# A change to a kernel

A Trainium2 kernel in raw Bass for eight cores. Each change is traced through the code before it is run; then its result is given, and at the end why.

## The inputs

From the reference program:

~~~python
kernel_name = 'mk_conv_preact_d1_conv_nchw384_be76ce'
_drawn_inputs = setup_inputs
def setup_inputs(seed: int = 0):
    np.random.seed(seed)
    _w = jnp.asarray
    def _rec_inputs():
        import jax
        import jax.numpy as jnp
        _gk = jax.random.key(seed)
        x = -4.65e-05 + 0.9999 * jax.random.normal(jax.random.fold_in(_gk, 1), (2, 384, 256, 256), jnp.float32)
        return x
    x = _rec_inputs()
    def _L0_conv_setup():
        import jax, jax.numpy as jnp
        import numpy as np
        B, DIM, H, W = (2, 384, 256, 256)
        HID = DIM * 1
        P = 8
        key = jax.random.key(seed)
        k0, k1, k2, k3, k4 = jax.random.split(key, 5)
        x = jax.random.normal(k0, (B, DIM, H, W), jnp.float32)
        fft_filter = jax.random.normal(k1, (HID, P, P // 2 + 1), jnp.float32)
        w_in = jax.random.normal(k2, (HID, DIM), jnp.float32) * (1.0 / np.sqrt(DIM))
        w_dw = jax.random.normal(k3, (HID, 1, 3, 3), jnp.float32) * (1.0 / 3.0)
        w_out = jax.random.normal(k4, (DIM, HID // 2), jnp.float32) * (1.0 / np.sqrt(HID // 2))
        return {'x': x, 'fft_filter': fft_filter, 'w_in': w_in, 'w_dw': w_dw, 'w_out': w_out}
    _L0_conv_all = _L0_conv_setup()
    _L0_conv_in = {k: v for k, v in _L0_conv_all.items() if k in ('fft_filter', 'w_in', 'w_dw', 'w_out', )}
    del _L0_conv_all
    return {
        "x": x,
        "L0_conv_fft_filter": _L0_conv_in["fft_filter"],
        "L0_conv_w_in": _L0_conv_in["w_in"],
        "L0_conv_w_dw": _L0_conv_in["w_dw"],
        "L0_conv_w_out": _L0_conv_in["w_out"],
    }
def setup_inputs(seed=0):
    import zlib
    import numpy as np
    out = dict(_drawn_inputs(seed))
    spreads = {}
    factors = {}
    for name, (base, spread) in spreads.items():
        noise = np.random.default_rng([zlib.crc32(name.encode()), seed]).standard_normal(out[name].shape)
        drawn = base * np.exp(spread * noise) if base else spread * noise
        out[name] = jnp.asarray(drawn.astype(out[name].dtype))
    for name, factor in factors.items():
        out[name] = (out[name] * factor).astype(out[name].dtype)
    return out
~~~

## The kernel

This version passes the check below. Parts that the changes do not touch are left out, as marked.

~~~python
from contextlib import ExitStack
import concourse.bass as bass
from concourse import mybir
F32 = mybir.dt.float32
F32R = mybir.dt.float32r
ALU = mybir.AluOpType
ACT = mybir.ActivationFunctionType
P = 128
EDGE = 8
NB, CH, H, W = 2, 384, 256, 256
CORES = 8
SIDE = H // 2
KT = CH // P
GROUPS = 32
CPG = CH // GROUPS
EPS = 1e-5
SR = 2 * EDGE
OWN = SIDE // SR
STRIPS = OWN + 1
TW = SIDE + 2
NPAIR = 4
PARTS = SIDE // (NPAIR * EDGE)
GROUPS_X = OWN * PARTS + 2
PC = NPAIR * EDGE
MOST = NPAIR + 1
UNIT = 2
XRING = 6
STRIP_PAIRS = PARTS * NPAIR + 1
PAIRS = OWN * STRIP_PAIRS + 2 * NPAIR + 1
UNITS = -(-PAIRS // UNIT)
AHEAD = 3
BXRING = AHEAD + 2
TFRING = 2 * NPAIR + 1
F_BANKS, M_BANKS, O_BANKS = 3, 2, 3
EARLY = 16
BN = 512
CHUNK = 2048
NCHUNK = H * W // CHUNK
IN_PIECES = KT * NCHUNK - 2
RING = 6
HID2 = CH // 2
LO = HID2 - P
def has_more(g):
    return g % PARTS == PARTS - 1 or g == GROUPS_X - 1
def pairs_of(g):
    first = g // PARTS * STRIP_PAIRS + g % PARTS * NPAIR
    return range(first, first + NPAIR + has_more(g)) if g < GROUPS_X else range(0)
def part_of(n):
    S, q = n // STRIP_PAIRS, n % STRIP_PAIRS
    p = min(q // NPAIR, (1 if S == OWN else PARTS - 1))
    return S * PARTS + p, q - p * NPAIR
FIRST_COLS = 3 * PC // 2
WINDOWS = ([(0, 1, SR - 1, 0, FIRST_COLS), (0, 1, SR - 1, FIRST_COLS, SIDE - FIRST_COLS)]
           + [(S, 0, SR, 0, SIDE) for S in range(1, OWN - 1)]
           + [(OWN - 1, 0, SR // 2, 0, SIDE), (OWN - 1, SR // 2, SR // 2, 0, SIDE), (OWN, 0, 1, 0, SIDE)])
NW = len(WINDOWS)
TENSOR_WINDOWS = (NW - 3, NW - 2)
SUMMED_AFTER = {(NW - 3, 1): NW - 3, (NW - 3, PARTS - 1): NW - 2}
PRODUCT_LATER = {0: 1, **{w: 4 for w in range(2, NW - 3)}, NW - 3: 5}
OUT_FROM = {1: 0, 2: 2, 3: 6}
def win_strip(w):
    return WINDOWS[w][0]
def win_first(w):
    return WINDOWS[w][1]
def win_rows(w):
    return WINDOWS[w][2]
def area(w):
    _, r0, nr, c0, nc = WINDOWS[w]
    return slice(r0, r0 + nr), slice(c0, c0 + nc)
def chunks(w):
    _, r0, nr, _, cols = WINDOWS[w]
    per = 512 // cols
    return [(max(r, r0), min(r + per, r0 + nr)) for r in range(r0 // per * per, r0 + nr, per)]
def out_products(w, p):
    if not 0 <= w < NW:
        return []
    every = [(m, n) for m in range(KT) for n in range(len(chunks(w)))]
    if p == 0:
        return []
    first, last = (len(every) * OUT_FROM.get(v, 12) // 12 for v in (p, p + 1))
    return every[first:last]
def products_before(w, p=0):
    return sum(KT * len(chunks(v)) for v in range(w)) + sum(len(out_products(w, v)) for v in range(p))
def there_before(w):
    def meet(v):
        return all(a.start < b.stop and b.start < a.stop for a, b in zip(area(v), area(w)))
    return max([v + 1 for v in range(w) if meet(v)], default=0)
def half_rows(w, h):
    mid = win_rows(w) // 2
    return slice(0, mid) if h == 0 else slice(mid, win_rows(w))
def bank_jobs(S, p):
    g = S * PARTS + p
    inverses = [("t", S, p, k) for k in range(KT)] if g < GROUPS_X else []
    inverses += [("right", S)] if g < GROUPS_X and has_more(g) else []
    outs = [("y", S - 1, m, c) for m, c in out_products(S - 1, p)]
    slots = [[] for _ in range(MOST)]
    if len(pairs_of(g + 1)) < NPAIR:
        slots[1], slots[3] = inverses, outs
        return slots
    last = len(pairs_of(g + 1)) - 1
    for i, name in enumerate(inverses):
        slots[min(i, 2) if S else 1].append(name)
    for i, name in enumerate(outs):
        slots[max(0, last - (len(outs) - 1 - i))].append(name)
    return slots
COLUMNS = {"t": 4 * 3, "right": 5, "y": 20}
PAIR_COLUMNS = 40
def tensor_share(S, p, i):
    work, until = 0, 0
    for v in range(PARTS):
        pairs = pairs_of(S * PARTS + v + 1)
        for n in range(len(pairs)):
            work += PAIR_COLUMNS
            if (v, n) == (p, i):
                until = work
            work += sum(COLUMNS[job[0]] for job in bank_jobs(S, v)[n])
        if (v, len(pairs)) == (p, i):
            until = work
    return until / work
def _bank_uses():
    use, n = {}, 0
    for S in range(NW + 1):
        for p in range(PARTS):
            names = sum(bank_jobs(S, p), [])
            if (S, p) in SUMMED_AFTER:
                w = SUMMED_AFTER[S, p]
                names += [("taps", w, c) for c in range(len(chunks(w)))]
            for name in names:
                use[name] = n
                n += 1
    return use
USE = _bank_uses()
DMA_TAPS = (((0, 1), (0, -1)), (), ((0, 1), (0, -1)))
TMPS = 2
def dma_taps(tile, w):
    return DMA_TAPS[tile] if 2 <= w < NW - 3 else ()
def dma_taps_before(tile, w):
    return sum(len(dma_taps(tile, v)) for v in range(w))
def dma_order(w):
    return [(k, i) for k in (2, 1, 0) for i in range(len(dma_taps(k, w)))]
PRODUCTS = [(w, k, i) for w in range(NW) for k, i in dma_order(w)]
def vector_taps(tile, w):
    if tile == 1 and w in TENSOR_WINDOWS:
        return 0
    return (8 if tile else 9) - len(dma_taps(tile, w))
def centers_before(tile, w):
    return w - (sum(v < w for v in TENSOR_WINDOWS) if tile == 1 else 0)
def taps_before(tile, w):
    return sum(vector_taps(tile, v) for v in range(w))
def conv_kernel(nc, x_all, x_px, x_own, w_in, w_out, w_dw, filt, dft, dft_t, select, group_mean, diag, out):
    with ExitStack() as ctx:
        def sb(name, shape, dt=F32):
            return ctx.enter_context(nc.sbuf_tensor(name, shape, dt))
        def sem(name):
            return ctx.enter_context(nc.semaphore(name))
        t_buf = sb("t_buf", [P, 2, KT, SR + 2, TW])
        acc = sb("acc", [P, KT, SR, SIDE])
        y = sb("y", [P, KT, SR, SIDE])
        xt = sb("xt", [P, XRING, UNIT, CH])
        bx_hi = sb("bx_hi", [P, BXRING, CH], F32R)
        bx_lo = sb("bx_lo", [P, BXRING, CH], F32R)
        tmp = sb("tmp", [P, TMPS, SR, SIDE])
        g1_hi = sb("g1_hi", [P, SR, SIDE], F32R)
        g1_lo = sb("g1_lo", [P, SR, SIDE], F32R)
        g2 = sb("g2", [P, SR, SIDE], F32R)
        pool_s = sb("pool_s", [P, 2])
        tf = sb("tf", [P, TFRING, CH])
# ... lines 168 to 192 left out
        ps = ctx.enter_context(nc.psum_tensor("ps", [P, 8, 512], F32))
# ... lines 194 to 217 left out
        emptied = sem("emptied")
        halo_ready = sem("halo_ready")
# ... lines 220 to 225 left out
        tap = [sem(f"tap{k}") for k in range(KT)]
        gelu_ready = sem("gelu_ready")
        g_ready = sem("g_ready")
        g1_ready = sem("g1_ready")
        g2_ready = sem("g2_ready")
        w_done = sem("w_done")
        res_in = [sem(f"res_in{m}") for m in range(KT)]
        stored = [sem(f"stored{m}") for m in range(KT)]
        late_res_in = [sem(f"late_res_in{m}") for m in range(KT)]
        late_x_in = sem("late_x_in")
        late_stored = sem("late_stored")
        def wait(eng, s, value):
            if value > 0:
                eng.wait_ge(s, value)
        def t_whole(S):
            return USE["right", S] + 1
        def dw_ops(w, k):
            strip, r0, nr, c0, cols = WINDOWS[w]
            dst = acc[:, k, r0:r0 + nr, c0:c0 + cols]
            centers, by_dmas, others = [], [], []
            for di in (-1, 0, 1):
                for dj in (-1, 0, 1):
                    if k == 1 and w in TENSOR_WINDOWS:
                        continue
                    op = (dst, t_buf[:, strip % 2, k, r0 + 1 + di:r0 + 1 + di + nr, c0 + 1 + dj:c0 + 1 + dj + cols],
                          taps[:, k, (di + 1) * 3 + dj + 1:(di + 1) * 3 + dj + 2])
                    by_dma = (di, dj) in dma_taps(k, w)
                    (centers if (di, dj) == (0, 0) else by_dmas if by_dma else others).append(op)
            return centers, by_dmas, others
        def tap_diag(tap):
            return xt[:].rearrange("p u q c -> p (u q c)")[:, tap * P:(tap + 1) * P]
        def tmp_rows(w, use):
            return tmp[:, use % TMPS, area(w)[0]]
        def gelu2(w):
            rows, cols = area(w)
            if w == 0:
                return tmp[P - LO:P, 0, rows, cols]
            return t_buf[P - LO:P, win_strip(w) % 2, 2, rows, 1 + cols.start:1 + cols.stop]
        def t_there(w):
            return USE["t", 0, 1, KT - 1] + 1 if w == 0 else t_whole(win_strip(w))
        y_last = xt[:, XRING - 1, UNIT - 1].rearrange("p (m c) -> p m c", m=KT)
        def y_of(w, m):
            rows, cols = area(w)
            return y_last[:, m:m + 1] if w == NW - 1 else y[:, m, rows, cols]
        def own(x, w, m):
            first, cols = win_strip(w) * SR - 1 + win_first(w), area(w)[1]
            return x[m, :, first:first + win_rows(w), cols]
        def bank(use):
            return ps[:, F_BANKS + M_BANKS + use % O_BANKS]
        def dft_bank(n):
            return ps[:, n % F_BANKS, 0:CH]
        def mix_bank(n):
            return ps[:, F_BANKS + n % M_BANKS, 0:CH]
        def t_bank(S, p, k):
            cols = PC if S < OWN else 2 * PC
            rows = SR if S < OWN else 1
            return bank(USE["t", S, p, k])[:, 0:rows * cols].rearrange("p (r c) -> p r c", c=cols)
        block = ctx.enter_context(nc.Block())
        @block.sync
        def _(sp):
            for dst, src in ((wi[:], w_in.rearrange("(k p) o -> p k o", p=P)),
                             (gmean_s, group_mean),
                             (wo_raw[:, 0], w_out[0:P]),
# ... lines 289 to 292 left out
                             (taps[:], w_dw.rearrange("(k p) o -> p k o", p=P))):
                sp.dma_start(dst, src).then_inc(set_in, 16)
            def load(u):
                if u >= UNITS:
                    return
                if u >= XRING:
                    sp.wait_ge(b_done, (u - XRING + 1) * UNIT)
                pairs = min(UNIT, PAIRS - u * UNIT)
                sp.dma_start(xt[:, u % XRING, 0:pairs].rearrange("p q c -> p (q c)"), x_px[u, :, 0:pairs * CH]
                             ).then_inc(xt_in[u % XRING], 16)
            def store(w, m):
                if not 0 <= w < NW:
                    return
                if w >= NW - 2:
                    sp.wait_ge(emptied, USE["y", w, m, len(chunks(w)) - 1] + 1)
                elif w == NW - 3:
                    sp.wait_ge(late_res_in[m], 16)
                else:
                    sp.wait_ge(res_in[m], (w + 1) * 16)
                sp.dma_start(own(out, w, m), y_of(w, m)).then_inc(stored[m] if w < NW - 3 else late_stored, 16)
            def load_late_x():
                for m in range(KT):
                    sp.wait_ge(stored[m], (NW - 3) * 16)
                sp.wait_ge(b_done, PAIRS)
                for w in (NW - 2, NW - 1):
                    for m in range(KT):
                        sp.dma_start(y_of(w, m), own(x_own, w, m)).then_inc(late_x_in, 16)
            for n in range(KT * NCHUNK):
                if n == KT * NCHUNK - EARLY:
                    for u in range(2):
                        load(u)
                wait(sp, chunk_used, n - RING + 1)
                if n < IN_PIECES:
                    sp.dma_start(ring[:, n % RING],
                                 x_all[n // NCHUNK, n % NCHUNK]).then_inc(chunk_in[n % RING], 16)
                    continue
                for i in range(CHUNK // BN):
                    piece = slice(i * BN, (i + 1) * BN)
                    sp.dma_start(ring[:, n % RING, piece], x_all[n // NCHUNK, n % NCHUNK, :, piece]
                                 ).then_inc(piece_in[n - IN_PIECES][i], 16)
            for u in range(2, XRING):
                load(u)
            u = XRING
            for S in range(NW + 1):
                for p in range(PARTS):
                    pairs = pairs_of(S * PARTS + p + 1)
                    while u < UNITS and pairs and (u - XRING + 1) * UNIT <= pairs[-1] + 1 + AHEAD:
                        load(u)
                        u += 1
                    if p < 2:
                        store(S - 2, p + 1)
                        if (S, p) == (NW - 2, 1):
                            load_late_x()
                    elif p == 2:
                        store(S - 1, 0)
            store(NW - 1, 1)
            store(NW - 1, 2)
            for m in range(KT):
                sp.wait_ge(stored[m], (NW - 3) * 16)
            sp.wait_ge(late_stored, 3 * KT * 16)
        @block.gpsimd
        def _(pool):
            nc.gpsimd.memset(wo2_lo[0:P - LO].bitcast(F32), 0.0).then_inc(wo2_padded, 1)
            pool.wait_ge(stat_ready, KT)
            nc.gpsimd.memset(t_buf[:, :, :, :, 0:1], 0.0).then_inc(zeroed, 1)
            nc.gpsimd.memset(t_buf[:, 0, :, 1, 1:TW], 0.0).then_inc(zeroed, 1)
            nc.gpsimd.memset(pool_s[:], 0.0).then_inc(pool_step, 1)
            def add_x(w, m):
                if not 0 <= w < NW - 2:
                    return
                pool.wait_ge(emptied, USE["y", w, m, len(chunks(w)) - 1] + 1)
                pool.dma_start(y_of(w, m), own(x_own, w, m), accum_op=ALU.add
                               ).then_inc(res_in[m] if w < NW - 3 else late_res_in[m], 16)
            def add_tap(w, n):
# ... lines 367 to 371 left out
                else:
                    pool.wait_ge(tap[k], taps_before(k, w + 1))
                use = PRODUCTS.index((w, k, i))
                pool.wait_ge(pool_step, use + 1)
# ... lines 376 to 387 left out
        def _(pe):
            pe.wait_ge(set_in, 176)
            nc.tensor.matmul(ps[:, 7, 0:CH], sel_s, filt_s, start=True, stop=True).then_inc(filter_made, 1)
            def group_sum(n, bank):
                pe.wait_ge(gs, (1, 6)[n])
                nc.tensor.matmul(ps[:, bank, 0:1], gmean_s, gst[:, (0, 3)[n]:(1, 4)[n]],
                                 start=True, stop=True).then_inc(gp, 1)
            def mean_share(bank):
                pe.wait_ge(gs, 13)
                for k in range(KT):
                    for c in range(KT):
                        mm = nc.tensor.matmul(ps[:, bank, k:k + 1], wi[:, c, k * P:(k + 1) * P], gst[:, 11:12],
                                              start=(c == 0), stop=(c == KT - 1))
                mm.then_inc(gp, 1)
            def forward(n):
                if n >= PAIRS:
                    return
                u, q = divmod(n, UNIT)
                if q == 0:
                    pe.wait_ge(xt_in[u % XRING], (u // XRING + 1) * 16)
                wait(pe, lo_ready, n - F_BANKS + 1)
                for k in range(KT):
                    mm = nc.tensor.matmul(dft_bank(n)[:, k * P:(k + 1) * P],
                                          xt[:, u % XRING, q, k * P:(k + 1) * P], dft_s[:],
                                          start=(k == 0), stop=(k == KT - 1))
                mm.then_inc(b_done, 1)
            def rest(n):
                if n >= PAIRS:
                    return
                if n == 0:
                    pe.wait_ge(diag_ready, 1)
                pe.wait_ge(bx_ready, n + 1)
                nc.tensor.matmul(dft_bank(n), minus_one[:], bx_hi[:, n % BXRING], start=False, stop=True,
                                 skip_group_check=True).then_inc(rest_done, 1)
            def mix(n):
                pe.wait_ge(lo_ready, n + 1)
                wait(pe, tf_ready, n - M_BANKS + 1)
                for k in range(KT):
                    hi = bx_hi[:, n % BXRING, k * P:(k + 1) * P]
                    lo = bx_lo[:, n % BXRING, k * P:(k + 1) * P]
                    if n == 0:
                        pe.wait_ge(wi_split, 2 * (k + 1))
                    nc.tensor.matmul(mix_bank(n), hi, wi_hi[:, k], start=(k == 0), stop=False)
                    nc.tensor.matmul(mix_bank(n), hi, wi_lo[:, k], start=False, stop=False)
                    mm = nc.tensor.matmul(mix_bank(n), lo, wi_hi[:, k], start=False, stop=(k == KT - 1))
                mm.then_inc(a_done, 1)
            def through_mixing(n):
                forward(n + AHEAD)
                mix(n)
                rest(n + AHEAD - 1)
            by_patch = dftt_s[:].rearrange("f (a r c) -> f a r c", a=2, c=EDGE)
            def inverse(S, p, k):
# ... lines 440 to 446 left out
                use = USE["t", S, p, k]
                wait(pe, emptied, use - O_BANKS + 1)
                for q in range(NPAIR):
                    o = t_bank(S, p, k)
# ... lines 451 to 459 left out
            def inverse_right(S):
                use = USE["right", S]
                pairs = pairs_of(min((S + 1) * PARTS, GROUPS_X) - 1)
                wait(pe, emptied, use - O_BANKS + 1)
                px = (by_patch[:, 0, 0, 0:2] if S == OWN
                      else dftt_s[:].rearrange("f (r c) -> f r c", c=EDGE)[:, :, 0])
                for k in range(KT):
                    mm = nc.tensor.matmul(bank(use)[:, k * SR:k * SR + px.shape[1]],
                                          tf[:, pairs[NPAIR] % TFRING, k * P:(k + 1) * P], px,
                                          start=True, stop=True)
                mm.then_inc(d_done, 1)
            def outward(w, m, n):
                if (m, n) == (0, 0):
                    pe.wait_ge(g1_ready, (w + 1) * 2)
                    pe.wait_ge(g2_ready, (w + 1) * 2)
                use = USE["y", w, m, n]
                wait(pe, emptied, use - O_BANKS + 1)
                r0, r1 = chunks(w)[n]
                cols = area(w)[1]
# ... lines 479 to 487 left out
            def bank_job(name, *which):
                {"t": inverse, "right": inverse_right, "y": outward}[name](*which)
            def sum_taps(w):
                pe.wait_ge(diag_made, 9)
                pe.wait_ge(emptied, t_there(w))
                pe.wait_ge(halo_ready, win_strip(w) * KT)
                for n, (r0, r1) in enumerate(chunks(w)):
                    use = USE["taps", w, n]
                    wait(pe, emptied, use - O_BANKS + 1)
                    o = bank(use).rearrange("p (r c) -> p r c", c=SIDE)
                    for tap in range(9):
# ... lines 499 to 525 left out
        def _(act):
            def evacuate_forward(n):
                if n >= PAIRS:
                    return
                act.wait_ge(b_done, n + 1)
                wait(act, a_done, n - BXRING + 1)
                nc.scalar.activation(bx_hi[:, n % BXRING], dft_bank(n), ACT.Identity).then_inc(bx_ready, 1)
            def evacuate_rest(n):
                if n >= PAIRS:
                    return
                act.wait_ge(rest_done, n + 1)
                nc.scalar.activation(bx_lo[:, n % BXRING], dft_bank(n), ACT.Identity).then_inc(lo_ready, 1)
            def buffer_free(S, k):
                if S >= 2:
                    w = S - 1
                    act.wait_ge(tap[k], taps_before(k, w + 1))
                    if k == 2:
                        act.wait_ge(g_ready, w * 2 + 1)
            def evacuate_inverse(S, p, k):
                done = KT * (S * PARTS + p) + S
                rows, cols = (1, 2 * PC) if S == OWN else (SR, PC)
                act.wait_ge(d_done, done + k + 1)
                if p == 0:
                    buffer_free(S, k)
                nc.scalar.activation(t_buf[:, S % 2, k, 2:2 + rows, 1 + p * cols:1 + (p + 1) * cols],
                                     t_bank(S, p, k), ACT.Identity, bias=beta[:, k:k + 1]).then_inc(emptied, 1)
            def evacuate_right(S):
                act.wait_ge(d_done, KT * min((S + 1) * PARTS, GROUPS_X) + S + 1)
                rows = 1 if S == OWN else SR
                for k in range(KT):
                    last = nc.scalar.activation(t_buf[:, S % 2, k, 2:2 + rows, TW - 1],
                                                bank(USE["right", S])[:, k * SR:k * SR + rows],
                                                ACT.Identity, bias=beta[:, k:k + 1])
                last.then_inc(emptied, 1)
            def evacuate_out(w, m, n):
                if w >= NW - 2:
                    return
                act.wait_ge(w_done, products_before(w) + m * len(chunks(w)) + n + 1)
                if n == 0:
                    wait(act, stored[m], there_before(w) * 16)
                r0, r1 = chunks(w)[n]
                dst = y_of(w, m)[:, r0 - win_first(w):r1 - win_first(w)]
                c = dst.shape[2]
                nc.scalar.activation(dst, bank(USE["y", w, m, n])[:, 0:(r1 - r0) * c
                                                                  ].rearrange("p (r c) -> p r c", c=c),
                                     ACT.Identity).then_inc(emptied, 1)
            def evacuate(name, *which):
                {"t": evacuate_inverse, "right": evacuate_right, "y": evacuate_out}[name](*which)
            def halo(S, k):
                if not 1 <= S < STRIPS:
                    return
                act.wait_ge(emptied, t_whole(S - 1))
                buffer_free(S, k)
                nc.scalar.activation(t_buf[:, S % 2, k, 0:2], t_buf[:, (S - 1) % 2, k, SR:SR + 2],
                                     ACT.Identity).then_inc(halo_ready, 1)
            def make_diag():
                act.wait_ge(b_done, PAIRS)
                for n in range(9):
                    nc.scalar.activation(tap_diag(n), minus_one[:].bitcast(F32), ACT.Copy,
                                         scale=taps[:, 1, n:n + 1]).then_inc(diag_made, 1)
            def evacuate_taps(w, n):
                act.wait_ge(summed, TENSOR_WINDOWS.index(w) * len(chunks(w)) + n + 1)
                if n == 0:
                    act.wait_ge(g1_ready, there_before(w) * 2)
                r0, r1 = chunks(w)[n]
                nc.scalar.activation(acc[:, 1, r0:r1], bank(USE["taps", w, n]).rearrange("p (r c) -> p r c", c=SIDE),
                                     ACT.Copy, scale=-1.0).then_inc(emptied, 1)
            def center(w, k, h):
                if not 0 <= w < NW:
                    return
                if h == 0:
                    act.wait_ge(emptied, t_there(w))
                    wait(act, halo_ready, win_strip(w) * KT)
                    wait(act, g1_ready if k == 1 else g2_ready, there_before(w) * 2)
                dst, src, weight = dw_ops(w, k)[0][0]
                rows = half_rows(w, h)
                if rows.stop > rows.start:
                    ins = nc.scalar.activation(dst[:, rows], src[:, rows], ACT.Copy, scale=weight)
                if h == 1:
                    ins.then_inc(center_ready[k], 1)
            def product(w, n, h):
                if n >= len(dma_order(w)):
                    return
                k, i = dma_order(w)[n]
                use = PRODUCTS.index((w, k, i))
                if h == 0 and use >= TMPS:
                    w_was, k_was, i_was = PRODUCTS[use - TMPS]
                    act.wait_ge(tap_in[k_was], (dma_taps_before(k_was, w_was) + i_was + 1) * 16)
                _, src, weight = dw_ops(w, k)[1][i]
                rows = half_rows(w, h)
                ins = nc.scalar.activation(tmp_rows(w, use)[:, rows], src[:, rows], ACT.Copy, scale=weight)
                if h == 1:
                    ins.then_inc(tmp_ready, 1)
            def gelu(w, k, h):
                if not 0 <= w < NW:
                    return
                if h == 0:
                    if dma_taps(k, w):
                        act.wait_ge(tap_in[k], dma_taps_before(k, w + 1) * 16)
                    else:
                        act.wait_ge(tap[k], taps_before(k, w + 1))
                src = (acc[:, 0] if k == 0 else acc[0:LO, 2])[:, *area(w)]
                dst = src if k == 0 else gelu2(w)
                rows = half_rows(w, h)
                if rows.stop > rows.start:
                    ins = nc.scalar.activation(dst[:, rows], src[:, rows], ACT.Gelu)
                if h == 1:
                    ins.then_inc(gelu_ready, 1)
            def leading_part(w, k, h):
                if not 0 <= w < NW:
                    return
                if h == 0:
                    act.wait_ge(g_ready, w * 2 + (2 if k == 1 else 1))
                    wait(act, w_done, products_before(there_before(w)))
                half = slice(0, P) if k == 1 else slice(P - LO, P)
                rows = slice(win_first(w) + half_rows(w, h).start, win_first(w) + half_rows(w, h).stop)
                at = half, rows, area(w)[1]
                if rows.stop > rows.start:
                    ins = nc.scalar.activation((g1_hi if k == 1 else g2)[at], acc[:, k][at], ACT.Identity)
                if h == 1:
                    ins.then_inc(g1_ready if k == 1 else g2_ready, 1)
            for n in range(AHEAD):
                evacuate_forward(n)
                if n < AHEAD - 1:
                    evacuate_rest(n)
            act.wait_ge(gs, 7)
            nc.scalar.activation(gst[:, 5:6], gst[:, 4:5], ACT.Sqrt).then_inc(ga, 1)
            act.wait_ge(zeroed, 2)
            for n in pairs_of(0):
                evacuate_forward(n + AHEAD)
                evacuate_rest(n + AHEAD - 1)
            act.wait_ge(beta_ready, 1)
            for S in range(NW + 1):
                w = S
                def halves(task, *which):
                    return [lambda h=h: task(*which, h) for h in range(2)]
                def whole(task, *which):
                    return [lambda: task(*which)]
                l1, l2 = halves(leading_part, w - 1, 1), halves(leading_part, w, 2)
                c1, c2 = halves(center, w, 1), halves(center, w, 2)
                if w in TENSOR_WINDOWS:
                    c1 = [lambda n=n, w=w: evacuate_taps(w, n) for n in range(len(chunks(w)))]
                m = [halves(product, w, n) for n in range(sum(len(t) for t in DMA_TAPS))] if w < NW else []
                before = halves(gelu, w - 1, 0) if w - 1 in PRODUCT_LATER and w > 1 else []
                g0, g2nd = halves(gelu, w, 0), halves(gelu, w, 2)
                h0, h1, h2 = (whole(halo, S, k) for k in range(KT))
                if w == 0:
                    between = (
                        MOST * ([],),
                        ([], [], c2[:1], c2[1:], []),
                        (c1[:1], c1[1:], [], [], []),
                        ([], [], g2nd[:1], g2nd[1:], []),
                    )
                elif w == NW:
                    between = ((l1, [], [], [], []),) + (PARTS - 1) * (MOST * ([],),)
                elif w == NW - 3:
                    between = (
                        (c2, before[:1], before[1:], [], [make_diag]),
                        (l1, [], h0 + h1 + h2, [], c1[:1] + g0 + g2nd + c1[1:]),
                        MOST * ([],),
                        ([], [], [], [], l2),
                    )
                elif w == NW - 2:
                    c1_last, c2_last = halves(center, NW - 1, 1), halves(center, NW - 1, 2)
                    between = (
                        (c2, l1, c2_last, c1_last, []),
                        (g0, c1[:1] + g2nd + c1[1:], [], [], []),
                        (l2, [], [], [], []),
                        (halves(leading_part, w, 1), [], [], [], []),
                    )
                elif w == NW - 1:
                    between = (
                        MOST * ([],),
                        MOST * ([],),
                        (g2nd, g0, [], [], []),
                        ([], [], [], [], l2),
                    )
                elif w == 1:
                    before = halves(leading_part, 0, 2) + halves(gelu, 0, 0)
                    between = (
                        (before + l1[:1], l1[1:], c2[:1], c2[1:], []),
                        (c1[:1], c1[1:], [], [], []),
                        ([], [], h0, h1, h2),
                        (g2nd[:1], g2nd[1:], g0[:1], g0[1:], l2),
                    )
                elif w == 2:
                    between = (
                        (l1[:1], l1[1:], c2[:1], c2[1:], m[0]),
                        (m[1][:1], m[1][1:], c1[:1], c1[1:], []),
                        ([], [], m[2][:1], m[2][1:], []),
                        (m[3][:1], m[3][1:], g2nd[:1] + h0, g2nd[1:] + h1 + h2, l2),
                    )
                else:
                    between = (
                        (c2, m[0], before[:1], before[1:], []),
                        (l1[:1], l1[1:], c1[:1], c1[1:], []),
                        (m[1][:1], m[1][1:], m[2][:1], m[2][1:], []),
                        (m[3][:1], m[3][1:], g2nd[:1] + h0, g2nd[1:] + h1 + h2, l2),
                    )
                for p in range(PARTS):
                    pairs = pairs_of(S * PARTS + p + 1)
                    for i in range(MOST):
                        if i < len(pairs):
                            evacuate_forward(pairs[i] + AHEAD)
                        for task in between[p][i]:
                            task()
                        if i < len(pairs):
                            evacuate_rest(pairs[i] + AHEAD - 1)
                        for job in bank_jobs(S, p)[i]:
                            evacuate(*job)
        @block.vector
        def _(dve):
            dve.wait_ge(set_in, 176)
# ... lines 739 to 742 left out
            for k, (hi, lo) in enumerate(((wo1_hi, wo1_lo), (wo2_hi, wo2_lo))):
                rows = slice(P - LO if k else 0, P)
                nc.vector.tensor_tensor(lo[rows], wo_raw[rows, k], hi[rows].bitcast(F32),
                                        ALU.subtract).then_inc(wo_split, 1)
# ... lines 747 to 766 left out
            def link(ins):
                done[0] += 1
                ins.then_inc(gs, 1)
                dve.wait_ge(gs, done[0])
# ... lines 771 to 781 left out
            link(nc.vector.reciprocal(v[6], v[5]))
            link(nc.vector.tensor_tensor(v[7], v[6], v[6], ALU.mult))
            link(nc.vector.tensor_tensor(v[8], v[7], v[4], ALU.mult))
            link(nc.vector.tensor_scalar(v[7], v[8], -0.5, 1.5, ALU.mult, ALU.add))
            link(nc.vector.tensor_tensor(v[10], v[6], v[7], ALU.mult))
            for k in range(KT):
                nc.vector.tensor_scalar(wi_hi[:, k], wi[:, k], v[10], None, ALU.mult).then_inc(wi_split, 1)
                dve.wait_ge(wi_split, 2 * k + 1)
                nc.vector.scalar_tensor_tensor(wi_lo[:, k], wi[:, k], v[10], wi_hi[:, k].bitcast(F32),
                                               ALU.mult, ALU.subtract).then_inc(wi_split, 1)
            link(nc.vector.tensor_tensor(v[11], v[9], v[10], ALU.mult))
            dve.wait_ge(zeroed, 2)
            dve.wait_ge(fil_ready, 1)
            def filtered(n):
                dve.wait_ge(a_done, n + 1)
                if n >= TFRING:
                    g = part_of(n - TFRING)[0]
                    dve.wait_ge(d_done, (g + 1) * KT + g // PARTS + has_more(g))
                nc.vector.tensor_tensor(tf[:, n % TFRING], mix_bank(n), fil[:], ALU.mult).then_inc(tf_ready, 1)
            def window(w):
                def first(op):
                    dst, src, weight = op
                    dve.wait_ge(emptied, t_there(w))
                    wait(dve, halo_ready, win_strip(w) * KT)
                    wait(dve, g_ready, there_before(w) * 2)
                    nc.vector.tensor_scalar(dst, src, weight, None, ALU.mult).then_inc(tap[0], 1)
                def other(k, n, op):
                    dst, src, weight = op
                    if n == 0:
                        dve.wait_ge(center_ready[k], centers_before(k, w + 1))
                    wait(dve, tap[k], taps_before(k, w) + n)
                    nc.vector.scalar_tensor_tensor(dst, src, weight, dst, ALU.mult, ALU.add).then_inc(tap[k], 1)
                def product(k):
                    second = 2 if w in TENSOR_WINDOWS else 0
                    dve.wait_ge(gelu_ready, w * 2 + (2 if k == second else 1))
                    if k == 0:
                        if w in TENSOR_WINDOWS:
                            dve.wait_ge(emptied, USE["taps", w, len(chunks(w)) - 1] + 1)
                        else:
                            dve.wait_ge(tap[1], taps_before(1, w + 1))
                        a = acc[:, 1, *area(w)]
                        nc.vector.tensor_tensor(a, a, acc[:, 0, *area(w)], ALU.mult).then_inc(g_ready, 1)
                    else:
                        a = acc[P - LO:P, 2, *area(w)]
                        nc.vector.tensor_tensor(a, a, gelu2(w), ALU.mult).then_inc(g_ready, 1)
                todo = []
                for k in range(KT):
                    centers, _, others = dw_ops(w, k)
                    steps = [lambda o=centers[0]: first(o)] if k == 0 else []
                    n0 = len(steps)
                    steps += [lambda k=k, n=n, o=o, n0=n0: other(k, n + n0, o) for n, o in enumerate(others)]
                    todo.append(steps)
                a, b, c = todo
                if 2 <= w < NW - 2:
                    return c + a + b[:-2], b[-2:], [lambda: product(2), lambda: product(0)]
                ops = a[:-2]
                for n in range(2):
                    ops += a[len(a) - 2 + n:len(a) - 1 + n] + c[n:n + 1]
                c = c[2:]
                ops += c[:-3]
                for n in range(3):
                    ops += c[len(c) - 3 + n:][:1] + b[n:n + 1]
                b = b[3:]
                return ops, b, [lambda: product(2), lambda: product(0)]
            def rest_of_g(w, k):
                dve.wait_ge(g1_ready if k == 1 else g2_ready, w * 2 + 1)
                wait(dve, w_done, products_before(there_before(w)))
                if k == 1:
                    nc.vector.tensor_tensor(g1_lo[:, *area(w)], acc[:, 1, *area(w)],
                                            g1_hi[:, *area(w)].bitcast(F32), ALU.subtract).then_inc(g1_ready, 1)
                else:
                    nc.vector.tensor_tensor(g2[0:LO, *area(w)], acc[P - LO:P, 2, *area(w)],
                                            g2[P - LO:P, *area(w)].bitcast(F32), ALU.subtract).then_inc(g2_ready, 1)
            def plus_x(w, i):
                m, n = divmod(i, len(chunks(w)))
                use = USE["y", w, m, n]
                if i == 0:
                    dve.wait_ge(late_x_in, 2 * KT * 16)
                dve.wait_ge(emptied, use)
                dve.wait_ge(w_done, products_before(w) + i + 1)
                r0, r1 = chunks(w)[n]
                y_rows = y_of(w, m)[:, r0 - win_first(w):r1 - win_first(w)]
                nc.vector.tensor_tensor(y_rows, bank(use)[:, 0:(r1 - r0) * SIDE].rearrange("p (r c) -> p r c", c=SIDE),
                                        y_rows, ALU.add).then_inc(emptied, 1)
            for n in pairs_of(0):
                filtered(n)
            dve.wait_ge(gp, 3)
            nc.vector.tensor_tensor(beta[:], ps[:, 6, 0:KT], taps[:, :, 9], ALU.mult).then_inc(beta_ready, 1)
            for S in range(NW + 1):
                w = S
# ... lines 872 to 917 left out
    rows = np.arange(EDGE)
# ... lines 919 to 948 left out
def kernel(x, L0_conv_fft_filter, L0_conv_w_in, L0_conv_w_dw, L0_conv_w_out):
# ... lines 950 to 991 left out
    args = [nc.dram_tensor(f"in_{n}", maps[0][n].shape, mybir.dt.from_np(maps[0][n].dtype),
                           kind="ExternalInput").ap() for n in names]
    out = nc.dram_tensor("out", (KT, P, SIDE, SIDE), F32, kind="ExternalOutput").ap()
# ... lines 995 to 1006 left out
~~~

## The check

Each version is built for the chip and then run in the instruction-level simulator with its race detector on. The run must end, and the outputs must be finite and agree with the reference within bounds. A version can fail by a data race, a semaphore race, a deadlock, NaN or inf, wrong values, a read of memory that it has not written, or a refusal by the build. The simulator fills memory that was never written with NaN and refuses most reads of bytes that still belong to an earlier tile.

## Change 1, to the kernel above

~~~diff
--- before.py
+++ after.py
@@ -57,7 +57,7 @@
 TENSOR_WINDOWS = (NW - 3, NW - 2)
 SUMMED_AFTER = {(NW - 3, 1): NW - 3, (NW - 3, PARTS - 1): NW - 2}
 PRODUCT_LATER = {0: 1, **{w: 4 for w in range(2, NW - 3)}, NW - 3: 5}
-OUT_FROM = {1: 0, 2: 2, 3: 6}
+OUT_FROM = {1: 0, 2: 3, 3: 7}
 def win_strip(w):
     return WINDOWS[w][0]
 def win_first(w):
@@ -97,7 +97,7 @@
     if len(pairs_of(g + 1)) < NPAIR:
         slots[1], slots[3] = inverses, outs
         return slots
-    last = len(pairs_of(g + 1)) - 1
+    last = NPAIR - 1
     for i, name in enumerate(inverses):
         slots[min(i, 2) if S else 1].append(name)
     for i, name in enumerate(outs):
@@ -139,12 +139,14 @@
 def dma_order(w):
     return [(k, i) for k in (2, 1, 0) for i in range(len(dma_taps(k, w)))]
 PRODUCTS = [(w, k, i) for w in range(NW) for k, i in dma_order(w)]
+def vector_first(w):
+    return 2 if 2 <= w < NW - 3 else 0
 def vector_taps(tile, w):
     if tile == 1 and w in TENSOR_WINDOWS:
         return 0
-    return (8 if tile else 9) - len(dma_taps(tile, w))
+    return (9 if tile == vector_first(w) else 8) - len(dma_taps(tile, w))
 def centers_before(tile, w):
-    return w - (sum(v < w for v in TENSOR_WINDOWS) if tile == 1 else 0)
+    return sum(tile != vector_first(v) and not (tile == 1 and v in TENSOR_WINDOWS) for v in range(w))
 def taps_before(tile, w):
     return sum(vector_taps(tile, v) for v in range(w))
 def conv_kernel(nc, x_all, x_px, x_own, w_in, w_out, w_dw, filt, dft, dft_t, select, group_mean, diag, out):
@@ -265,8 +267,12 @@
             return USE["t", 0, 1, KT - 1] + 1 if w == 0 else t_whole(win_strip(w))
         y_last = xt[:, XRING - 1, UNIT - 1].rearrange("p (m c) -> p m c", m=KT)
         def y_of(w, m):
+            if w == NW - 1:
+                return y_last[:, m:m + 1]
             rows, cols = area(w)
-            return y_last[:, m:m + 1] if w == NW - 1 else y[:, m, rows, cols]
+            if w == NW - 2:
+                return tmp[:, m // 2, SR // 2 * (m % 2):SR // 2 * (m % 2 + 1)]
+            return y[:, m, rows, cols]
         def own(x, w, m):
             first, cols = win_strip(w) * SR - 1 + win_first(w), area(w)[1]
             return x[m, :, first:first + win_rows(w), cols]
@@ -311,8 +317,7 @@
                     sp.wait_ge(res_in[m], (w + 1) * 16)
                 sp.dma_start(own(out, w, m), y_of(w, m)).then_inc(stored[m] if w < NW - 3 else late_stored, 16)
             def load_late_x():
-                for m in range(KT):
-                    sp.wait_ge(stored[m], (NW - 3) * 16)
+                sp.wait_ge(gelu_ready, (NW - 3) * 2)
                 sp.wait_ge(b_done, PAIRS)
                 for w in (NW - 2, NW - 1):
                     for m in range(KT):
@@ -341,7 +346,7 @@
                         u += 1
                     if p < 2:
                         store(S - 2, p + 1)
-                        if (S, p) == (NW - 2, 1):
+                        if (S, p) == (NW - 3, 1):
                             load_late_x()
                     elif p == 2:
                         store(S - 1, 0)
@@ -596,7 +601,7 @@
                 if h == 0:
                     act.wait_ge(emptied, t_there(w))
                     wait(act, halo_ready, win_strip(w) * KT)
-                    wait(act, g1_ready if k == 1 else g2_ready, there_before(w) * 2)
+                    wait(act, (g_ready, g1_ready, g2_ready)[k], there_before(w) * 2)
                 dst, src, weight = dw_ops(w, k)[0][0]
                 rows = half_rows(w, h)
                 if rows.stop > rows.start:
@@ -608,6 +613,9 @@
                     return
                 k, i = dma_order(w)[n]
                 use = PRODUCTS.index((w, k, i))
+                if h == 0 and n == 0:
+                    act.wait_ge(emptied, t_there(w))
+                    wait(act, halo_ready, win_strip(w) * KT)
                 if h == 0 and use >= TMPS:
                     w_was, k_was, i_was = PRODUCTS[use - TMPS]
                     act.wait_ge(tap_in[k_was], (dma_taps_before(k_was, w_was) + i_was + 1) * 16)
@@ -662,7 +670,7 @@
                 def whole(task, *which):
                     return [lambda: task(*which)]
                 l1, l2 = halves(leading_part, w - 1, 1), halves(leading_part, w, 2)
-                c1, c2 = halves(center, w, 1), halves(center, w, 2)
+                c0, c1, c2 = (halves(center, w, k) for k in range(KT))
                 if w in TENSOR_WINDOWS:
                     c1 = [lambda n=n, w=w: evacuate_taps(w, n) for n in range(len(chunks(w)))]
                 m = [halves(product, w, n) for n in range(sum(len(t) for t in DMA_TAPS))] if w < NW else []
@@ -710,17 +718,17 @@
                     )
                 elif w == 2:
                     between = (
-                        (l1[:1], l1[1:], c2[:1], c2[1:], m[0]),
-                        (m[1][:1], m[1][1:], c1[:1], c1[1:], []),
-                        ([], [], m[2][:1], m[2][1:], []),
-                        (m[3][:1], m[3][1:], g2nd[:1] + h0, g2nd[1:] + h1 + h2, l2),
+                        (l1[:1], l1[1:], m[0][:1], m[0][1:], []),
+                        (c0[:1], c0[1:], m[1][:1], m[1][1:], []),
+                        (c1, m[2], m[3][:1], m[3][1:], []),
+                        (g2nd[:1], g2nd[1:], h0 + h1, h2, l2),
                     )
                 else:
                     between = (
-                        (c2, m[0], before[:1], before[1:], []),
-                        (l1[:1], l1[1:], c1[:1], c1[1:], []),
-                        (m[1][:1], m[1][1:], m[2][:1], m[2][1:], []),
-                        (m[3][:1], m[3][1:], g2nd[:1] + h0, g2nd[1:] + h1 + h2, l2),
+                        (m[0], before[:1], before[1:], m[1][:1], []),
+                        (l1[:1], l1[1:], c0, m[1][1:], []),
+                        (c1, m[2], m[3][:1], m[3][1:], []),
+                        (g2nd[:1], g2nd[1:], h0 + h1, h2, l2),
                     )
                 for p in range(PARTS):
                     pairs = pairs_of(S * PARTS + p + 1)
@@ -799,15 +807,15 @@
                     dve.wait_ge(d_done, (g + 1) * KT + g // PARTS + has_more(g))
                 nc.vector.tensor_tensor(tf[:, n % TFRING], mix_bank(n), fil[:], ALU.mult).then_inc(tf_ready, 1)
             def window(w):
-                def first(op):
+                def first(k, op):
                     dst, src, weight = op
                     dve.wait_ge(emptied, t_there(w))
                     wait(dve, halo_ready, win_strip(w) * KT)
-                    wait(dve, g_ready, there_before(w) * 2)
-                    nc.vector.tensor_scalar(dst, src, weight, None, ALU.mult).then_inc(tap[0], 1)
+                    wait(dve, g_ready if k == 0 else g2_ready, there_before(w) * 2)
+                    nc.vector.tensor_scalar(dst, src, weight, None, ALU.mult).then_inc(tap[k], 1)
                 def other(k, n, op):
                     dst, src, weight = op
-                    if n == 0:
+                    if n == 0 and k != vector_first(w):
                         dve.wait_ge(center_ready[k], centers_before(k, w + 1))
                     wait(dve, tap[k], taps_before(k, w) + n)
                     nc.vector.scalar_tensor_tensor(dst, src, weight, dst, ALU.mult, ALU.add).then_inc(tap[k], 1)
@@ -827,7 +835,7 @@
                 todo = []
                 for k in range(KT):
                     centers, _, others = dw_ops(w, k)
-                    steps = [lambda o=centers[0]: first(o)] if k == 0 else []
+                    steps = [lambda k=k, o=centers[0]: first(k, o)] if k == vector_first(w) else []
                     n0 = len(steps)
                     steps += [lambda k=k, n=n, o=o, n0=n0: other(k, n + n0, o) for n, o in enumerate(others)]
                     todo.append(steps)
~~~

### Trace

1. The diff in order.
 - `OUT_FROM` splits a window's output products 3/4/5 over parts 1 to 3. `last = NPAIR - 1` ends them in slot 3.
 - `vector_first` gives tile 2's centre to the vector engine for windows 2..7. `vector_taps` and `centers_before` follow it.
 - `y_of(9, m)` now lies in `tmp`.
 - `load_late_x` waits on `gelu_ready` and moves to (S,p) = (8,1).
 - `center` gains a `g_ready` wait for k = 0, and `product` gains two waits.
 - The `between` tables for w = 2 and w = 3..7 are reordered with c0 in place of c2.
 - `first` takes k, `other` skips the centre wait for the `vector_first` tile, and `todo` follows.

2. Constants. SIDE = 128, SR = 16, OWN = 8, PARTS = 4, NW = 11, TENSOR_WINDOWS = (8, 9), PAIRS = 145, UNITS = 73. Windows 2..7 cover strips 1..6, windows 8 and 9 strip 7, window 10 strip 8.

3. Are all products still emitted once, in one order? A full window has 12: bounds 0,3,7,12. Window 0 has 6: 0,1,3,6. Window 1 has 9: 0,2,5,9. Window 10 has 3: 0,0,1,3. Each range meets the next. For part 1 the slots are 1,2,3; for part 2, 0..3; for part 3, 0,0,1,2,3. `USE`, the tensor engine's jobs and `evacuate` all come from `bank_jobs`, so bank numbers and `emptied` values move together. `l2` at part 3, slot 4 waits for `products_before(w)`, and the last product sits in slot 3, ahead of it.

4. Do the tap counts match the instructions? For w = 2..7, tile 2 has `first` plus 6 `other` = 7 = 9-2; tile 0 has 6 = 8-2; tile 1 has 8. For tile 0, `n0 = 0`, so n = 0 waits `center_ready[0] >= centers_before(0, w+1)`: 1 at w = 2, 6 at w = 7. Tile 2 at w = 8 wants 3: centres were made at windows 0, 1 and 8. The tables emit c0 only at S = 2..7 and c2 no longer there. `center_ready`'s declaration is left out, so whether it has an entry 0 cannot be read; it is indexed by k like `tap`.

5. Is `first(2, ...)` ordered with readers of `acc[:, 2]`? It waits `g2_ready >= 2w`, hence both `leading_part(w-1, 2)` and `rest_of_g(w-1, 2)` are done. Could the vector engine wait on its own later `rest_of_g`? Before, `other(2, 0)` needed `center_ready[2]`, whose centre waited on the same `g2_ready >= 2w`. The vector engine's order already had to satisfy that, so no new cycle comes from this wait.

6. Is the scalar engine's write of `acc[:, 0]` ordered? `center(w, 0)` waits `g_ready >= 2w`, that is both products of window w-1, of which `product(0)` is the last reader of that tile. For w = 2 the value is 4, through `there_before(2) = 2`. The accumulating taps of w-1 finished before `gelu(w-1, 0)` through `tap_in`. At S = 3..7 `gelu(w-1, 0)` is issued in part 0 and c0 in part 1, so c0's wait does not need a later scalar instruction. This closes.

7. With c2 removed, which waits vanish from the scalar queue? They were `emptied`, `halo_ready` and `g2_ready`. The first two are restored in `product` for n = 0. The third also protected `tmp[0]` at w = 2: `gelu2(0)` lies in `tmp[P-LO:P, 0]` and the vector engine reads it in `product(2)` of window 0, while product uses 0 and 1 have no `tap_in` wait. In the new table `l1` runs in slots 0 and 1 before `m[0]`; `leading_part(1, 1)` waits `g_ready >= 1*2+2 = 4`, so window 0's read is complete.

8. Ring of `tmp` in a middle window, w = 5. `m[0]` is use 12 and waits for use 10, (4, 0, 0). `m[1]` waits for (4, 0, 1). `m[2]` waits for (5, 2, 0) and so for all seven tile 2 taps, the first seven window ops on the vector queue; it now stands in part 2, slot 1 instead of slots 2 and 3. The order m[0], m[1], m[2], m[3] is kept. `gelu(5, 2)` waits all its `tap_in`, before it overwrites `t_buf` tile 2 rows 0..15. The halo reads rows 16 and 17, so its new place does not meet them.

9. `tmp` as window 9's output. m = 0, 1, 2 get plane 0 rows 0:8, plane 0 rows 8:16 and plane 1 rows 0:8: disjoint, shape [128, 8, 128], equal to `own(x_own, 9, m)`. The last product is of window 7. `gelu_ready >= 16` counts two gelus per window; the sixteenth in queue order is `gelu(7, 0)` at S = 8, part 0, before window 8's. Both gelus of window 7 wait their full `tap_in`, so every read of `tmp` has landed. `plus_x` waits 96 on `late_x_in` before reading, and its operands are one PSUM and one SBUF input. The dropped `stored` wait guarded `y`, which window 9 no longer uses.

10. Can the earlier `load_late_x` block the sync queue? At S = 8, part 0, pairs end at 144, and (u-5)*2 <= 148 admits every unit up to 72, so all loads are issued. `store(6, 2)` is issued just before, so `evacuate_out(7, ...)` finds its `stored` values of 112. `b_done` 145 and `gelu(7, 0)` need nothing queued behind it. `y_last` starts at column 4224 of `xt`, clear of the diagonals' 1152 columns.

11. Is there a cycle through output products now one slot earlier? For w = 3..7, `outward` first runs at part 1, slot 1 and waits `g1_ready >= 2w`, counting from window w-1. `l1` precedes it: slots 0 and 1, ahead of `evacuate_rest`. It also needs `rest_of_g(w-1, 1)` on the vector queue. Tile 0's first tap now needs c0, which the scalar engine issues in slot 2, behind an `evacuate_forward` that needs the tensor engine past `outward`. If `rest_of_g(w-1, 1)` stood behind tile 0's taps, this would lock. The vector loop that places it is left out, as is the tensor loop; seven tile 2 taps precede tile 0, which gives it room. No printed line shows the cycle.

12. Does tile 1 still start in time? c1 stands in part 2, slot 0, after `l1`, and its taps come after 7 + 6 others. Its `g1_ready >= 2w` was required before also. No cycle is visible here.

13. Weighing. No race or wrong count survives the printed lines. The riskiest new access is the late load into `tmp`, closed by `sp.wait_ge(gelu_ready, (NW - 3) * 2)` together with the `tap_in` waits in `gelu`. The remaining doubt is a deadlock from the queue order of step 11, possible but unsupported by a printed line. The forecast is a pass.

Verdict before the run: it passes the check (chance of passing: 71 in 100).

### Result

The version passed the check. It also gave the right result on a Trainium2 chip.

## Why change 1 passed

A near version failed with a data race:

~~~text
RaceCondition: Single-core race (core 0)
READ(t_buf) without proper synchronization with prior op WRITE(t_buf) which is Activation instruction #218, but this READ is only synchronized with Activation instructions through #212.
Prior Instruction I-4939 : ACT Activation wait:S[g_ready]>=3 out=[dt.float32@t_buf_set+4680:[[14040, 128], [1, 260]]] in=[dt.float32@t_buf_set+13780:[[14040, 128], [1, 260]], 0, 1, 0] func=ActivationFunctionType.Identity  update:S[halo_ready]++1
[cut]
~~~

From that version to this one:

~~~diff
--- before.py
+++ after.py
@@ -347,5 +347,5 @@
                     if p < 2:
                         store(S - 2, p + 1)
-                        if (S, p) == (NW - 3, 2):
+                        if (S, p) == (NW - 3, 1):
                             load_late_x()
                     elif p == 2:
@@ -614,4 +614,7 @@
                 k, i = dma_order(w)[n]
                 use = PRODUCTS.index((w, k, i))
+                if h == 0 and n == 0:
+                    act.wait_ge(emptied, t_there(w))
+                    wait(act, halo_ready, win_strip(w) * KT)
                 if h == 0 and use >= TMPS:
                     w_was, k_was, i_was = PRODUCTS[use - TMPS]
~~~

The easiest place to break was the removal of `c2`. In the kernel before the change, `center(w, 2, 0)` stood ahead of every product of windows 2 to 7. It ran `act.wait_ge(emptied, t_there(w))` and `wait(act, halo_ready, win_strip(w) * KT)`. The new tables start windows 3 to 7 with `m[0]`, and `c0`, which also carries these waits, comes only in part 1.

The near version lacked the two waits in `product`. Its message names a scalar-engine halo write: it waits `g_ready >= 3`, which is `buffer_free(2, 2)`, and it starts at 4680 = 2 * 18 * 130, so plane 0, tile 2. Window 3 lies in strip 2. The reader is not named. `first` on the vector engine has its own `halo_ready` wait, so the first read of these rows that the differing lines guard is `product(3, 0, 0)`. That is tile 2, tap (0, -1), which `dw_ops` appends first; its first half reads rows 1 to 8, and the halo writes rows 0 and 1, so row 1 meets. The reader was ordered only through #212; the writer is #218.

The passing version waits `halo_ready >= 2 * 3 = 6` first, and `emptied` for the evacuated rows. The rule follows from the message and the repair together: queue order on the scalar engine did not count as synchronization for this read. The Trainium skill's VectorE page likewise reports stale same-engine reads without a semaphore, one ScalarE case included.

The moved `load_late_x` does not bear on this read.

The trace in hindsight. Step 7 decided it: it listed the waits that went with `c2` and found `emptied` and `halo_ready` "restored in `product` for n = 0". It did not say that the halo's writer and the product share the scalar queue, and step 13 ranked the late load into `tmp` as riskier.

Step 11 left the place of `rest_of_g` open, since the vector and tensor loops are left out; the run ended, so no such lock occurs. Step 4 could not see whether `center_ready` has an entry 0; the build and run settle that it does. Step 8 leaned on `add_tap`, partly left out, for `m[2]` waiting on all seven tile 2 taps.

To carry over. When a change moves or drops the first instruction of a window on an engine, list the semaphore waits it carried and check that the new first reader of the same buffer has them, even where the writer sits on the same queue.
